# A change to a kernel

A Trainium2 kernel in Tile for eight cores. Each change is traced through the code before it is run; then its result is given, and at the end why.

## The inputs

From the reference program:

~~~python
kernel_name = 'mk_prb_d1_jaxref_r8_2837e1'
~~~

The reference program's inputs, by name, type and shape, before any split over the cores:

~~~text
L0_attn_hidden_states: bfloat16 [8, 512, 128]
L0_attn_Wq: bfloat16 [128, 128]
L0_attn_bq: bfloat16 [128]
L0_attn_Wk: bfloat16 [128, 128]
L0_attn_bk: bfloat16 [128]
L0_attn_Wv: bfloat16 [128, 128]
L0_attn_bv: bfloat16 [128]
L0_attn_Wo: bfloat16 [128, 128]
L0_attn_bo: bfloat16 [128]
L0_attn_Wpk: bfloat16 [128, 128]
L0_attn_bpk: bfloat16 [128]
L0_attn_Wpq: bfloat16 [128, 128]
L0_attn_bpq: bfloat16 [128]
L0_attn_rel_emb: bfloat16 [64, 128]
L0_attn_ln_g: bfloat16 [128]
L0_attn_ln_b: bfloat16 [128]
L0_ffn_router_w: bfloat16 [8, 128]
L0_ffn_w1_w: bfloat16 [8, 512, 128]
L0_ffn_w1_b: bfloat16 [8, 512]
L0_ffn_w2_w: bfloat16 [8, 128, 512]
L0_ffn_w2_b: bfloat16 [8, 128]
L0_ffn_wg_w: bfloat16 [8, 512, 128]
L0_ffn_wg_b: bfloat16 [8, 512]
~~~

## The kernel

This version passes the check below. Parts that the changes do not touch are left out, as marked.

~~~python
import ml_dtypes
import numpy as np
import concourse.bass as bass
from concourse import mybir
BF = mybir.dt.bfloat16
F32 = mybir.dt.float32
ACTF = mybir.ActivationFunctionType
ALU = mybir.AluOpType
AX = mybir.AxisListType
NH, HD, S, H = 16, 8, 512, 128
E, F = 8, 512
SCALE = float(1.0 / np.sqrt(np.float32(24.0)))
# ... lines 13 to 22 left out
UZ = 383
UY = 191
WZ = 368
WY = 176
GROUPS = [(0, 0), (0, 1), (1, 0), (1, 1)]
def make_consts():
# ... lines 29 to 31 left out
    parts["ident"] = np.eye(128)
    oh1 = np.zeros((128, UZ))
    for u in range(UZ):
        oh1[bucket(191 - u), u] = 1
    oh2 = np.zeros((128, UY))
    for u in range(UY):
        oh2[bucket(u - 95), u] = 1
    parts["oh1"] = oh1
    parts["oh2"] = oh2
    perm = np.zeros((128, 128))
    for i in range(128):
        perm[(i % 16) * 8 + i // 16, i] = 1
    parts["perm"] = perm
    n1 = 256 + UZ + UY
    for t in range(2):
        for rot in range(2):
# ... lines 48 to 51 left out
            for i in range(128):
                if h[i] // 8 == t:
                    base = ((h[i] % 8) * 16 + 32 * rot) % 128
# ... lines 55 to 58 left out
            parts["sel%d%d" % (t, rot)] = sel
            parts["r8%d%d" % (t, rot)] = r8
            parts["m63%d%d" % (t, rot)] = m63
            parts["m0%d%d" % (t, rot)] = m0
# ... lines 63 to 69 left out
        if r < 8:
            mm[i] = 1
        elif 9 <= r <= 11:
            s = r - 9
            mm[i] = (k // 32 == s)
            ind[i] = (x >= 32 * s + 96)
        elif 12 <= r <= 14:
            s = r - 11
            mm[i] = (k // 32 == s)
            ind[i] = (x < 32 * s - 64)
    parts["mmid"] = mm
    parts["ind"] = ind
    sz = np.zeros((128, 128))
    for j in range(4):
        sz[32 * j + 8, 32 * j: 32 * j + 32] = 1
    parts["selz"] = sz
    for gi, (t, par) in enumerate(GROUPS):
        so = np.zeros((128, 128))
        for j in range(4):
            for dd in range(8):
                so[8 * (8 * t + par + 2 * j) + dd, 32 * j + dd] = 1
        parts["selo%d" % gi] = so
    parts["dmask"] = (15 - p[:, None] // 8 == np.arange(16)[None, :]).astype(np.float64)
    off = {}
    cur = 0
    cols = []
    for n, a in parts.items():
        off[n] = (cur, a.shape[1])
        cur += a.shape[1]
        cols.append(a)
    cb = np.concatenate(cols, 1).astype(ml_dtypes.bfloat16)
    cf = np.zeros((128, 3), np.float32)
    for par in range(2):
        cf[:, par] = ((p // 16) % 2 == par)
    cf[:, 2] = (row == 8)
    return cb, off, cf, n1
def input_shard_spec():
    return {"L0_attn_hidden_states": (("core_a", "core_b", "hbm"), None, None)}
def ppos(c, q):
    if c == 0:
        return q + 64
    if c == 1:
        return q if q < 64 else (q + 704 if q < 320 else q + 256)
    if c == 2:
        return q + 1792 if q < 192 else (q + 1344 if q < 448 else q + 2048)
    return q + 1984
PIECES = [(0, 0, 512), (1, 0, 64), (1, 64, 320), (1, 320, 512), (2, 0, 192), (2, 192, 448), (2, 448, 512),
          (3, 0, 512)]
def kernel(tc, ins, outs):
    nc = tc.nc
    cbn, off, cfn, n1 = make_consts()
    cb_d = nc.inline_tensor(cbn, name="const_bf")
    cf_d = nc.inline_tensor(cfn, name="const_f32")
    g = {k.replace("L0_", ""): v for k, v in ins.items()}
    out = outs[0]
    with tc.sbuf_pool(name="sb", bufs=1) as sb, \
            tc.sbuf_pool(name="wk", bufs=3) as wk, \
            tc.sbuf_pool(name="pp", bufs=8) as pp, \
            tc.psum_pool(name="pu", bufs=3) as pu, \
            tc.psum_pool(name="pg", bufs=2) as pg, \
            tc.tile_pool(name="dr", bufs=1, space=bass.MemoryType.DRAM) as dr, \
            tc.manual_schedule():
        def T(shape, dt, name):
            return sb.tile(shape, dt, name=name, tag=name)
        def unit():
            return pu.tile([128, 2, 512], F32, name="unit", tag="unit")
        def bank(dt=F32, n=512):
            return pg.tile([128, n], dt, name="bank", tag="bank")
        rel = T([64, 128], BF, "rel")
        xt = T([128, 4, 128], BF, "xt")
        cb = T([128, cbn.shape[1]], BF, "cb")
        cf = T([128, 3], F32, "cf")
        lng = T([64, 128], BF, "lng")
        lnb = T([64, 128], BF, "lnb")
        W = {n: T([128, 128], BF, n) for n in ["Wq", "Wk", "Wpk", "Wpq", "Wv", "Wo"]}
        cols = T([128, 4], BF, "cols")
        rows = T([1, 3, 128], BF, "rows")
        rwn = T([8, 128], BF, "rwn")
        b2 = T([8, 128], BF, "b2")
        bn_ = T([32, 2, 128], BF, "bn")
# ... lines 150 to 167 stand in the diff
        nc.vector.memset(onesq[:], 1.0)
        epsc = T([128, 8], F32, "epsc")
        nc.vector.memset(epsc[:], -0.5)
        wT = {}
        def load_expert(e):
            for n in ("wg", "w1"):
                wT[n, e] = T([128, 1, 512], BF, "%sT%d" % (n, e))
                nc.sync.dma_start_transpose(wT[n, e][:], g["ffn_%s_w" % n][e])
            wT["w2", e] = T([128, 4, 128], BF, "w2T%d" % e)
            nc.sync.dma_start_transpose(wT["w2", e][:], g["ffn_w2_w"][e])
        def C(n, rows_=128):
            o, w = off[n]
            return cb[0:rows_, o:o + w]
        rst = T([64, 6], F32, "rst")
        rmv = T([64, 2], F32, "rmv")
        st = T([128, 4, 6], F32, "st")
        mv = T([128, 4, 2], F32, "mv")
        rve = T([64, 1], F32, "rve")
        ve = T([128, 4], F32, "ve")
        rrs = T([64, 1], F32, "rrs")
        rs = T([128, 4], F32, "rs")
        nc.vector.bn_stats(rst[:], rel[:])
        nc.vector.bn_aggr(rmv[:], rst[:])
        nc.vector.tensor_scalar(rve[:], rmv[:, 1:2], 1e-5, None, op0=ALU.add)
        nc.gpsimd.tensor_tensor(out=rrs[:], in0=rve[:], in1=epsc[0:64, 0:1], op=ALU.pow)
        for c in range(4):
            nc.vector.bn_stats(st[:, c, :], xt[:, c, :])
        for c in range(4):
# ... lines 196 to 205 stand in the diff
        nc.gpsimd.dma_start(out=rows[:, 2, :], in_=g["attn_bo"][None, :])
        V1 = T([128, 4, 16, 32], BF, "V1")
        nc.gpsimd.memset(V1[:], 1.0)
        NBK = 3
        BKs = [T([128, 32 * 32 + 16], BF, "BK%d" % i) for i in range(NBK)]
# ... lines 211 to 305 stand in the diff
        nc.tensor.matmul(pl[:, 32:40], lhsT=onesq[:], rhs=rwT, start=True, stop=True)
        lg = T([128, 5, 8], F32, "lg")
        nc.vector.tensor_copy(lg[:], pl[:, 0:40].rearrange("p (c e) -> p c e", c=5))
        mrs = T([128, 4], F32, "mrs")
        nc.vector.tensor_tensor(out=mrs[:], in0=mv[:, :, 0], in1=rs[:], op=ALU.mult)
        lg2 = T([128, 2, 4, 8], F32, "lg2")
        nc.vector.tensor_tensor(out=lg2[:, 0], in0=lg[:, 0:4, :], in1=rs[:, :, None].to_broadcast([128, 4, 8]),
# ... lines 313 to 352 stand in the diff
            for rot in range(2):
# ... lines 354 to 395 stand in the diff
            g1 = (32 * j + 32) % 128
            un = unit()
            def mm(o, c, v, rot, q0, q1, start):
                b = g1 if rot else g0
                nc.tensor.matmul(o, lhsT=KA[v, t, par][b:b + 32, 128 * c:128 * c + 128],
                                 rhs=QB[t, rot][b:b + 32, 64 + q0:64 + q1], start=start, stop=True,
                                 skip_group_check=True, tile_position=(b, 0))
            mm(un[:, 0, 0:320], 0, "low", 1, 192, 512, True)
            mm(un[:, 1, 192:512], 3, "up", 0, 0, 320, True)
            mm(un[:, 0, 320:512], 1, "low", 1, 320, 512, False)
            mm(un[:, 1, 0:192], 2, "up", 0, 0, 192, False)
            P = pp.tile([128, 2560], BF, name="P", tag="P")
            p = P[:]
            nc.scalar.activation(bass.AP(p.tensor, p.offset + 256, [list(p.ap[0]), [1536, 2], [1, 512]]), un[:],
                                 ACTF.Exp, scale=SCALE)
            return P
        def expand(gi, j, n):
            hh = 8 * GROUPS[gi][0] + GROUPS[gi][1] + 2 * j
            BQ = wk.tile([128, 16, 32], BF, name="BQ", tag="BQ")
            nc.vector.tensor_tensor(out=BQ[:], in0=BQc[:, hh, None, :].to_broadcast([128, 16, 32]),
                                    in1=C("dmask")[:, :, None].to_broadcast([128, 16, 32]), op=ALU.mult)
            BK = BKs[n % NBK]
            nc.gpsimd.tensor_tensor(out=BK[:, 0:1024].rearrange("p (a x) -> p a x", a=32)[:, :, 16:32],
                                    in0=BKc[:, hh, :, None].to_broadcast([128, 32, 16]),
                                    in1=C("dmask")[:, None, :].to_broadcast([128, 32, 16]), op=ALU.mult)
            return BQ, BK
        def mid(gi, j, BQ, BK, P):
            t, par = GROUPS[gi]
            g0 = 32 * j
            g1 = (32 * j + 32) % 128
            un = unit()
            def mm(o, c, v, rot, rhs, start):
                b = g1 if rot else g0
                nc.tensor.matmul(o, lhsT=KA[v, t, par][b:b + 32, 128 * c:128 * c + 128], rhs=rhs, start=start,
                                 stop=False, skip_group_check=True, tile_position=(b, 0))
            qa = QM[t, 0][g0:g0 + 32]
            qb = QM[t, 1][g1:g1 + 32]
            ba = QB[t, 0][g0:g0 + 32]
            bb = QB[t, 1][g1:g1 + 32]
            mm(un[:, 0, 0:64], 1, "up", 0, ba[:, 64:128], True)
            mm(un[:, 1, 448:512], 2, "low", 1, bb[:, 64 + 448:64 + 512], True)
            mm(un[:, 0, 64:128], 0, "mid0", 0, qa[:, 0, 64:128], False)
            mm(un[:, 1, 384:448], 3, "mid1", 1, qb[:, 3, 0:64], False)
            for c in range(3):
                mm(un[:, 0, 128 * c + 128:128 * c + 256], c + 1, "mid0", 0, qa[:, c + 1, :], False)
                mm(un[:, 1, 128 * c:128 * c + 128], c, "mid1", 1, qb[:, c, :], False)
            for o in range(-64, 192, 16):
                c0 = 1 if o < 0 else 0
                c1 = 3 if o >= 128 else 4
                b, col = (0, o + 64) if o < 64 else (1, o - 64)
                ov = un[:, b, :].rearrange("p (c x) -> p c x", c=4)[:, c0:c1, col:col + 16]
                a0 = 8 * c0 + o // 16
                n = c1 - c0
                rhs = BQ[:, :, a0:a0 + 8 * (n - 1) + 1:8].rearrange("p r c -> p c r")
                nc.tensor.matmul(ov, lhsT=Z[gi, j][:, 176 - o:176 - o + 128], rhs=rhs, start=False, stop=False,
                                 skip_group_check=True)
            for c in range(4):
                for i in range(2):
                    seq = []
                    for s in range(4):
                        lo = 32 * s - 64
                        lo = max(lo, 0) if c == 0 else lo
                        seq.append((s, 0, lo, 64))
                    for s in (3, 2, 1, 0):
                        hi = 32 * s + 96
                        hi = min(hi, 128) if c == 3 else hi
                        seq.append((s, 1, 64, hi))
                    for s, b, lo, hi in seq:
                        col = 128 * c + (lo + 64 if b == 0 else lo - 64)
                        y = lo - 32 * s - 16 * i + 80
                        a = 32 * (8 * c + 2 * s + i)
                        st_ = 16 if i == 0 else 0
                        nc.tensor.matmul(un[32 * s:32 * s + 32, b, col:col + hi - lo],
                                         lhsT=BK[:, a + st_:a + st_ + 32], rhs=ZZ[gi, j][:, y:y + hi - lo],
                                         start=False, stop=(i == 1), skip_group_check=True,
                                         tile_position=(0, 32 * s))
            p = P[:]
            nc.scalar.activation(bass.AP(p.tensor, p.offset, [list(p.ap[0]), [128, 2], [768, 4], [1, 128]]),
                                 un[:].rearrange("p b (c x) -> p b c x", c=4), ACTF.Exp, scale=SCALE)
        ctxT = {}
        def pv(gi, Ps):
            t, par = GROUPS[gi]
            pvb = bank()
            for c, q0, q1 in PIECES:
                for j in range(4):
                    h = 8 * t + par + 2 * j
                    a = ppos(c, q0)
                    nc.tensor.matmul(pvb[32 * j:32 * j + 32, q0:q1], lhsT=V1[:, c, h, :], rhs=Ps[j][:, a:a + q1 - q0],
                                     start=(c == 0), stop=(c == 3), skip_group_check=True, tile_position=(0, 32 * j))
            cz = wk.tile([128, 512], BF, name="cz", tag="cz")
            nc.vector.tensor_copy(cz[:], pvb[:])
            zb = bank()
            nc.tensor.matmul(zb[:], lhsT=C("selz"), rhs=cz[:], start=True, stop=True)
            rz = wk.tile([128, 512], F32, name="rz", tag="rz")
            nc.vector.reciprocal(rz[:], zb[:])
            ctxT[gi] = T([128, 4, 128], BF, "ctxT%d" % gi)
            nc.vector.tensor_tensor(out=ctxT[gi][:], in0=pvb[:].rearrange("p (x c) -> p c x", c=4),
                                    in1=rz[:].rearrange("p (x c) -> p c x", c=4), op=ALU.mult)
        acc = T([128, 4, 128], F32, "acc")
        def ffn_in(e, fc, hT):
            u = unit()
            nc.tensor.matmul(u[:, 0, :], lhsT=wT["wg", e][:, 0, 128 * fc:128 * fc + 128], rhs=xnT[:],
                             start=True, stop=True)
            nc.tensor.matmul(u[:, 1, :], lhsT=wT["w1", e][:, 0, 128 * fc:128 * fc + 128], rhs=xnT[:],
                             start=True, stop=True)
            y = wk.tile([128, 512], BF, name="y", tag="y")
            i = 4 * e + fc
# ... lines 503 to 509 stand in the diff
                for fc in range(4):
# ... lines 511 to 543 stand in the diff
            for fc in range(4):
# ... lines 545 to 621 stand in the diff
~~~

## The check

Each version is built for the chip and then run in the instruction-level simulator with its race detector on. The run must end, and the outputs must be finite and agree with the reference within bounds. A version can fail by a data race, a semaphore race, a deadlock, NaN or inf, wrong values, a read of memory that it has not written, or a refusal by the build. The simulator fills memory that was never written with NaN and refuses most reads of bytes that still belong to an earlier tile. Tile gives a tile its slot at its first write; tiles of one tag take their slots in the order in which the code first writes them, while other ready work may be reordered; a deadlock over slots is found when the kernel is built.

## Change 1, to the kernel above

~~~diff
--- before.py
+++ after.py
@@ -150,18 +150,15 @@
         nc.sync.dma_start(out=xt[:], in_=g["attn_hidden_states"][0].rearrange("(p c) d -> p c d", p=128))
         nc.scalar.dma_start(out=rel[:], in_=g["attn_rel_emb"][:, :])
         nc.sync.dma_start(out=cb[:, 0:n1], in_=cb_d[:, 0:n1])
+        nc.scalar.dma_start(out=W["Wk"][:], in_=g["attn_Wk"][:, :])
+        nc.gpsimd.dma_start(out=rwn[:], in_=g["ffn_router_w"][:, :])
+        nc.gpsimd.dma_start(out=bn_[:, 0, :], in_=g["ffn_wg_b"].rearrange("e (c p) -> (e c) p", p=128))
+        nc.gpsimd.dma_start(out=bn_[:, 1, :], in_=g["ffn_w1_b"].rearrange("e (c p) -> (e c) p", p=128))
+        nc.scalar.dma_start(out=W["Wq"][:], in_=g["attn_Wq"][:, :])
         nc.scalar.dma_start(out=lng[:], in_=g["attn_ln_g"][None, :].to_broadcast([64, 128]))
-        nc.sync.dma_start(out=W["Wk"][:], in_=g["attn_Wk"][:, :])
         nc.scalar.dma_start(out=lnb[:], in_=g["attn_ln_b"][None, :].to_broadcast([64, 128]))
-        nc.sync.dma_start(out=W["Wq"][:], in_=g["attn_Wq"][:, :])
         nc.scalar.dma_start(out=W["Wpk"][:], in_=g["attn_Wpk"][:, :])
         nc.scalar.dma_start(out=W["Wpq"][:], in_=g["attn_Wpq"][:, :])
-        nc.scalar.dma_start(out=cols[:, 0:1], in_=g["attn_bq"][:, None])
-        nc.scalar.dma_start(out=cols[:, 1:2], in_=g["attn_bk"][:, None])
-        nc.sync.dma_start(out=rows[:, 0, :], in_=g["attn_bpk"][None, :])
-        nc.sync.dma_start(out=rows[:, 1, :], in_=g["attn_bpq"][None, :])
-        nc.sync.dma_start(out=cb[:, n1:], in_=cb_d[:, n1:])
-        nc.sync.dma_start(out=cf[:], in_=cf_d[:, :])
         ones = T([1, 512], BF, "ones")
         nc.vector.memset(ones[:], 1.0)
         onesq = T([128, 128], BF, "onesq")
@@ -196,10 +193,12 @@
             nc.vector.bn_aggr(mv[:, c, :], st[:, c, :])
         nc.vector.tensor_scalar(ve[:], mv[:, :, 1], 1e-5, None, op0=ALU.add)
         nc.gpsimd.tensor_tensor(out=rs[:], in0=ve[:], in1=epsc[:, 0:4], op=ALU.pow)
-        nc.gpsimd.dma_start(out=rwn[:], in_=g["ffn_router_w"][:, :])
+        nc.gpsimd.dma_start(out=cols[:, 0:1], in_=g["attn_bq"][:, None])
+        nc.gpsimd.dma_start(out=cols[:, 1:2], in_=g["attn_bk"][:, None])
+        nc.gpsimd.dma_start(out=rows[:, 0, :], in_=g["attn_bpk"][None, :])
+        nc.gpsimd.dma_start(out=rows[:, 1, :], in_=g["attn_bpq"][None, :])
+        nc.gpsimd.dma_start(out=cf[:], in_=cf_d[:, :])
         nc.gpsimd.dma_start(out=W["Wv"][:], in_=g["attn_Wv"][:, :])
-        nc.gpsimd.dma_start(out=bn_[:, 0, :], in_=g["ffn_wg_b"].rearrange("e (c p) -> (e c) p", p=128))
-        nc.gpsimd.dma_start(out=bn_[:, 1, :], in_=g["ffn_w1_b"].rearrange("e (c p) -> (e c) p", p=128))
         nc.gpsimd.dma_start(out=b2[:], in_=g["ffn_w2_b"][:, :])
         nc.gpsimd.dma_start(out=W["Wo"][:], in_=g["attn_Wo"][:, :])
         nc.gpsimd.dma_start(out=cols[:, 2:3], in_=g["attn_bv"][:, None])
@@ -211,95 +210,46 @@
         for b in BKs:
             nc.gpsimd.memset(b[:], 0.0)
         load_expert(0)
+        nc.sync.dma_start(out=cb[:, n1:], in_=cb_d[:, n1:])
+        load_expert(1)
+        Wp = {}
+        for n in ("Wk", "Wq"):
+            Wp[n] = T([128, 128], BF, n + "p")
+            nc.scalar.copy(Wp[n][:].rearrange("c (d h) -> c h d", d=8), W[n][:].rearrange("c (h d) -> c h d", d=8))
         re0 = T([64, 128], F32, "re0")
         nc.vector.tensor_scalar(re0[:], rel[:], rmv[:, 0:1], rrs[:, 0:1], op0=ALU.subtract, op1=ALU.mult)
         nc.vector.tensor_tensor(out=re0[:], in0=re0[:], in1=lng[:], op=ALU.mult)
         reb = T([64, 128], BF, "reb")
         nc.vector.tensor_tensor(out=reb[:], in0=re0[:], in1=lnb[:], op=ALU.add)
-        pr = bank(BF, 1024)
-        nc.tensor.transpose(pr[:, 0:64], reb[:], C("ident", 64)[:, 0:64])
-        reT = T([128, 64], BF, "reT")
-        nc.scalar.copy(reT[:], pr[:, 0:64])
         xn = T([128, 4, 128], BF, "xn")
         for c in range(4):
             nc.vector.tensor_scalar(xn[:, c, :], xt[:, c, :], mv[:, c, 0:1], rs[:, c:c + 1],
                                     op0=ALU.subtract, op1=ALU.mult)
-        ppo = bank()
-        for i, n in enumerate(["Wpk", "Wpq"]):
-            o = ppo[0:64, 128 * i:128 * i + 128]
-            nc.tensor.matmul(o, lhsT=reT[:], rhs=W[n][:], start=True, stop=False)
-            nc.tensor.matmul(o, lhsT=ones[:, 0:64], rhs=rows[:, i, :], start=False, stop=True)
-        pos = T([64, 256], BF, "pos")
-        nc.scalar.copy(pos[:].rearrange("p (i d h) -> p i h d", i=2, d=8),
-                       ppo[0:64, 0:256].rearrange("p (i h d) -> p i h d", i=2, d=8))
+        pT2 = bank(BF, 1024)
+        for c in range(4):
+            nc.tensor.transpose(pT2[:, 128 * c:128 * c + 128], xt[:, c, :], C("ident"))
+        nc.tensor.transpose(pT2[:, 512:520], rwn[:], C("ident", 8)[:, 0:8])
+        nc.tensor.transpose(pT2[:, 520:552], bn_[:, 0, :], C("ident", 32)[:, 0:32])
+        nc.tensor.transpose(pT2[:, 552:584], bn_[:, 1, :], C("ident", 32)[:, 0:32])
         pT = bank(BF, 1024)
         for c in range(4):
             nc.tensor.transpose(pT[:, 128 * c:128 * c + 128], xn[:, c, :], C("ident"))
         xnT = T([128, 512], BF, "xnT")
         xnN = T([128, 512], BF, "xnN")
         xnP = xnN[:].rearrange("p (a r) -> p r a", r=16)
-        pe = unit()
-        nc.tensor.matmul(pe[:, 0, 0:UZ], lhsT=pos[:, 0:128], rhs=C("oh1", 64), start=True, stop=True)
-        nc.tensor.matmul(pe[:, 1, 0:UY], lhsT=pos[:, 128:256], rhs=C("oh2", 64), start=True, stop=True)
+        nc.vector.tensor_copy(xnT[:], pT[:, 0:512])
+        xTr = T([128, 584], BF, "xTr")
+        nc.scalar.copy(xTr[:], pT2[:, 0:584])
         nc.vector.tensor_copy(xnN[:].rearrange("q (p c) -> q p c", c=4),
                               pT[:, 0:512].rearrange("q (c p) -> q p c", c=4))
-        nc.vector.tensor_copy(xnT[:], pT[:, 0:512])
-        pE = T([128, UZ + UY], BF, "pE")
-        pkE = pE[:, 0:UZ]
-        pqE = pE[:, UZ:UZ + UY]
-        nc.scalar.copy(pkE, pe[:, 0, 0:UZ])
-        nc.vector.tensor_copy(pqE, pe[:, 1, 0:UY])
-        p_d = dr.tile([128, UZ + UY], BF, name="p_d", tag="p_d")
-        nc.sync.dma_start(out=p_d[:, :], in_=pE[:])
-        colf = T([128, 4], F32, "colf")
-        pcl = bank()
-        nc.tensor.matmul(pcl[:, 0:2], lhsT=C("perm"), rhs=cols[:, 0:2], start=True, stop=True)
-        nc.vector.tensor_copy(colf[:, 0:2], pcl[:, 0:2])
-        pcol = T([128, 2], F32, "pcol")
-        Wp = {}
-        for n in ("Wk", "Wq"):
-            Wp[n] = T([128, 128], BF, n + "p")
-            nc.gpsimd.tensor_copy(Wp[n][:].rearrange("c (d h) -> c h d", d=8),
-                                  W[n][:].rearrange("c (h d) -> c h d", d=8))
-        pqk = unit()
-        nc.tensor.matmul(pqk[:, 1, :], lhsT=Wp["Wk"][:], rhs=xnP, start=True, stop=True)
-        nc.tensor.matmul(pqk[:, 0, :], lhsT=Wp["Wq"][:], rhs=xnP, start=True, stop=True)
-        kp = T([128, 512], BF, "kp")
-        qp = T([128, 512], BF, "qp")
-        nc.scalar.activation(kp[:], pqk[:, 1, :], ACTF.Identity, bias=colf[:, 1:2])
-        nc.vector.tensor_scalar(qp[:], pqk[:, 0, :], colf[:, 0:1], None, op0=ALU.add)
-        q_d = dr.tile([16, 128, 32], BF, name="q_d", tag="q_d")
-        k_d = dr.tile([16, 128, 32], BF, name="k_d", tag="k_d")
-        nc.scalar.dma_start(out=bass.AP(k_d[:, :, :].tensor, 15 * 4096, [[32, 128], [-4096, 16], [1, 32]]), in_=kp[:].rearrange("p (r a) -> p r a", r=16))
-        nc.scalar.dma_start(out=bass.AP(q_d[:, :, :].tensor, 15 * 4096, [[32, 128], [-4096, 16], [1, 32]]), in_=qp[:].rearrange("p (r a) -> p r a", r=16))
-        nc.vector.tensor_copy(pcol[:, 0:1], pqE[:, UY - 1:UY])
-        nc.vector.tensor_copy(pcol[:, 1:2], pqE[:, 0:1])
-        BQc = T([128, 16, 32], BF, "BQc")
-        BKc = T([128, 16, 32], BF, "BKc")
-        Z, ZZ = {}, {}
-        def fetch_qk():
-            for dst, d in ((BKc, k_d), (BQc, q_d)):
-                nc.scalar.dma_start(out=dst[:].rearrange("p h a -> p (h a)"),
-                                    in_=d[:, :, :].rearrange("r (d h) a -> (r d) (h a)", d=8))
-        def fetch(gi, j, eng):
-            t, par = GROUPS[gi]
-            h = 8 * t + par + 2 * j
-            z = T([128, UZ + WY], BF, "Z%d" % h)
-            eng.dma_start(out=z[:], in_=bass.AP(p_d[:, :].tensor, h * (UZ + UY),
-                                                [[1, 16], [16 * (UZ + UY), 8], [1, UZ + WY]]))
-            Z[gi, j] = z
-            ZZ[gi, j] = z[:, UZ:UZ + WY]
-        pT2 = bank(BF, 1024)
-        for c in range(4):
-            nc.tensor.transpose(pT2[:, 128 * c:128 * c + 128], xt[:, c, :], C("ident"))
-        nc.tensor.transpose(pT2[:, 512:520], rwn[:], C("ident", 8)[:, 0:8])
-        nc.tensor.transpose(pT2[:, 520:552], bn_[:, 0, :], C("ident", 32)[:, 0:32])
-        nc.tensor.transpose(pT2[:, 552:584], bn_[:, 1, :], C("ident", 32)[:, 0:32])
-        xTr = T([128, 584], BF, "xTr")
-        nc.vector.tensor_copy(xTr[:], pT2[:, 0:584])
         rwT = xTr[:, 512:520]
         bgf = T([128, 64], F32, "bgf")
         nc.vector.tensor_copy(bgf[:], xTr[:, 520:584])
+        lgt = T([128, 4, 8], F32, "lgt")
+        mx = T([128, 4, 8], F32, "mx")
+        ex = T([128, 4, 8], F32, "ex")
+        gt = T([128, 4, 8], F32, "gt")
+        gtb = T([128, 4, 8], BF, "gtb")
         pl = bank()
         for c in range(4):
             nc.tensor.matmul(pl[:, 8 * c:8 * c + 8], lhsT=xTr[:, 128 * c:128 * c + 128], rhs=rwT, start=True, stop=True)
@@ -313,40 +263,106 @@
                                 op=ALU.mult)
         nc.vector.tensor_tensor(out=lg2[:, 1], in0=lg[:, 4:5, :].to_broadcast([128, 4, 8]),
                                 in1=mrs[:, :, None].to_broadcast([128, 4, 8]), op=ALU.mult)
-        lgt = T([128, 4, 8], F32, "lgt")
         nc.vector.tensor_tensor(out=lgt[:], in0=lg2[:, 0], in1=lg2[:, 1], op=ALU.subtract)
-        mx = T([128, 4, 8], F32, "mx")
         for c in range(4):
             nc.vector.max(mx[:, c, :], lgt[:, c, :])
-        ex = T([128, 4, 8], F32, "ex")
         nc.vector.tensor_tensor(out=ex[:], in0=lgt[:], in1=mx[:, :, 0:1].to_broadcast([128, 4, 8]), op=ALU.subtract)
         nc.scalar.activation(ex[:], ex[:], ACTF.Exp)
+        def gates():
+            sm = T([128, 4], F32, "sm")
+            nc.vector.reduce_sum(sm[:], ex[:], axis=AX.X)
+            nc.vector.reciprocal(sm[:], sm[:])
+            mk = T([128, 4, 8], F32, "mk")
+            nc.vector.tensor_tensor(out=mk[:], in0=lgt[:], in1=mx[:, :, 1:2].to_broadcast([128, 4, 8]), op=ALU.is_ge)
+            nc.vector.tensor_tensor(out=gt[:], in0=ex[:], in1=mk[:], op=ALU.mult)
+            nc.vector.tensor_tensor(out=gt[:], in0=gt[:], in1=sm[:, :, None].to_broadcast([128, 4, 8]), op=ALU.mult)
+            nc.vector.tensor_copy(gtb[:], gt[:])
+        pE = T([128, UZ + UY], BF, "pE")
+        pkE = pE[:, 0:UZ]
+        pqE = pE[:, UZ:UZ + UY]
+        p_d = dr.tile([128, UZ + UY], BF, name="p_d", tag="p_d")
+        pcol = T([128, 2], F32, "pcol")
+        reT = T([128, 64], BF, "reT")
+        pos = T([64, 256], BF, "pos")
+        def pos1():
+            pr = bank(BF, 1024)
+            nc.tensor.transpose(pr[:, 0:64], reb[:], C("ident", 64)[:, 0:64])
+            nc.scalar.copy(reT[:], pr[:, 0:64])
+        def pos2():
+            ppo = bank()
+            for i, n in enumerate(["Wpk", "Wpq"]):
+                o = ppo[0:64, 128 * i:128 * i + 128]
+                nc.tensor.matmul(o, lhsT=reT[:], rhs=W[n][:], start=True, stop=False)
+                nc.tensor.matmul(o, lhsT=ones[:, 0:64], rhs=rows[:, i, :], start=False, stop=True)
+            nc.scalar.copy(pos[:].rearrange("p (i d h) -> p i h d", i=2, d=8),
+                           ppo[0:64, 0:256].rearrange("p (i h d) -> p i h d", i=2, d=8))
+        def pos3():
+            pe = unit()
+            nc.tensor.matmul(pe[:, 0, 0:UZ], lhsT=pos[:, 0:128], rhs=C("oh1", 64), start=True, stop=True)
+            nc.tensor.matmul(pe[:, 1, 0:UY], lhsT=pos[:, 128:256], rhs=C("oh2", 64), start=True, stop=True)
+            nc.scalar.copy(pkE, pe[:, 0, 0:UZ])
+            nc.scalar.copy(pqE, pe[:, 1, 0:UY])
+            nc.sync.dma_start(out=p_d[:, :], in_=pE[:])
+            nc.vector.tensor_copy(pcol[:, 0:1], pqE[:, UY - 1:UY])
+            nc.vector.tensor_copy(pcol[:, 1:2], pqE[:, 0:1])
+        colf = T([128, 4], F32, "colf")
+        kp = T([128, 512], BF, "kp")
+        qp = T([128, 512], BF, "qp")
+        q_d = dr.tile([16, 128, 32], BF, name="q_d", tag="q_d")
+        k_d = dr.tile([16, 128, 32], BF, name="k_d", tag="k_d")
+        BQc = T([128, 16, 32], BF, "BQc")
+        BKc = T([128, 16, 32], BF, "BKc")
+        def kq1():
+            pcl = bank()
+            nc.tensor.matmul(pcl[:, 0:2], lhsT=C("perm"), rhs=cols[:, 0:2], start=True, stop=True)
+            nc.scalar.copy(colf[:, 0:2], pcl[:, 0:2])
+            pqk = unit()
+            nc.tensor.matmul(pqk[:, 1, :], lhsT=Wp["Wk"][:], rhs=xnP, start=True, stop=True)
+            nc.tensor.matmul(pqk[:, 0, :], lhsT=Wp["Wq"][:], rhs=xnP, start=True, stop=True)
+            nc.scalar.activation(kp[:], pqk[:, 1, :], ACTF.Identity, bias=colf[:, 1:2])
+            nc.scalar.activation(qp[:], pqk[:, 0, :], ACTF.Identity, bias=colf[:, 0:1])
+            for d, a in ((k_d, kp), (q_d, qp)):
+                nc.sync.dma_start(out=bass.AP(d[:, :, :].tensor, 15 * 4096, [[32, 128], [-4096, 16], [1, 32]]),
+                                  in_=a[:].rearrange("p (r a) -> p r a", r=16))
+        def fetch_qk():
+            for dst, d in ((BKc, k_d), (BQc, q_d)):
+                nc.sync.dma_start(out=dst[:].rearrange("p h a -> p (h a)"),
+                                  in_=d[:, :, :].rearrange("r (d h) a -> (r d) (h a)", d=8))
+        Z, ZZ = {}, {}
+        def fetch(gi, j, eng):
+            t, par = GROUPS[gi]
+            h = 8 * t + par + 2 * j
+            z = T([128, UZ + WY], BF, "Z%d" % h)
+            eng.dma_start(out=z[:], in_=bass.AP(p_d[:, :].tensor, h * (UZ + UY),
+                                                [[1, 16], [16 * (UZ + UY), 8], [1, UZ + WY]]))
+            Z[gi, j] = z
+            ZZ[gi, j] = z[:, UZ:UZ + WY]
         QB, QM, KA = {}, {}, {}
-        def prep_mm(t):
-            qn = qp[:].rearrange("p (r a) -> p a r", r=16)
-            kn = kp[:].rearrange("p (r a) -> p a r", r=16)
+        qn = qp[:].rearrange("p (r a) -> p a r", r=16)
+        kn = kp[:].rearrange("p (r a) -> p a r", r=16)
+        KB, EX, EV = {}, {}, {}
+        def prepA(t):
             pc = bank()
             for rot in range(2):
                 s = C("sel%d%d" % (t, rot))
                 nc.tensor.matmul(pc[:, 2 * rot:2 * rot + 1], lhsT=s, rhs=pkE[:, 0:1], start=True, stop=True)
                 nc.tensor.matmul(pc[:, 2 * rot + 1:2 * rot + 2], lhsT=s, rhs=pkE[:, UZ - 1:UZ], start=True, stop=True)
-            kb = T([128, 4], F32, "kb%d" % t)
-            nc.vector.tensor_copy(kb[:], pc[:, 0:4])
-            exm = {}
+            KB[t] = T([128, 4], F32, "kb%d" % t)
+            nc.scalar.copy(KB[t][:], pc[:, 0:4])
             for v, rot in (("up", 0), ("low", 1)):
                 e_ = T([128, 128], BF, "ex%s%d" % (v, t))
                 nc.vector.scalar_tensor_tensor(out=e_[:], in0=C("r8%d%d" % (t, rot)),
                                                scalar=pcol[:, (1 - rot):(2 - rot)],
                                                in1=C("sel%d%d" % (t, rot)), op0=ALU.mult, op1=ALU.add)
-                exm[v] = e_
+                EX[t, v] = e_
             for rot in range(2):
                 e_ = T([128, 128], BF, "exm%d%d" % (t, rot))
                 nc.vector.scalar_tensor_tensor(out=e_[:], in0=C("m63%d%d" % (t, rot)), scalar=pcol[:, 0:1],
                                                in1=C("sel%d%d" % (t, rot)), op0=ALU.mult, op1=ALU.add)
                 nc.vector.scalar_tensor_tensor(out=e_[:], in0=C("m0%d%d" % (t, rot)), scalar=pcol[:, 1:2], in1=e_[:],
                                                op0=ALU.mult, op1=ALU.add)
-                exm["mid%d" % rot] = e_
-            mul = {"p": kb}
+                EX[t, "mid%d" % rot] = e_
+        def prepB(t):
             ku = unit()
             nc.tensor.matmul(ku[:, 0, :], lhsT=C("sel%d0" % t), rhs=qn, start=True, stop=True)
             nc.tensor.matmul(ku[:, 1, :], lhsT=C("sel%d1" % t), rhs=qn, start=True, stop=True)
@@ -354,42 +370,42 @@
                 qb = T([128, 640], BF, "QB%d%d" % (t, rot))
                 nc.gpsimd.memset(qb[:, 0:64], 0.0)
                 nc.gpsimd.memset(qb[:, 576:640], 0.0)
-                if t == 0 and rot == 0:
-                    nc.scalar.activation(qb[:, 64:576], ku[:, rot, :], ACTF.Identity, bias=cf[:, 2:3])
-                else:
-                    nc.vector.tensor_scalar(qb[:, 64:576], ku[:, rot, :], cf[:, 2:3], None, op0=ALU.add)
+                nc.scalar.activation(qb[:, 64:576], ku[:, rot, :], ACTF.Identity, bias=cf[:, 2:3])
                 QB[t, rot] = qb
-            kl = unit()
-            nc.tensor.matmul(kl[:, 0, :], lhsT=exm["low"][:], rhs=kn, start=True, stop=True)
-            nc.tensor.matmul(kl[:, 1, :], lhsT=exm["up"][:], rhs=kn, start=True, stop=True)
-            ev = {}
-            ev["low"] = T([128, 512], BF, "kal%d" % t)
-            ev["up"] = T([128, 512], BF, "kau%d" % t)
-            if t == 0:
-                nc.scalar.activation(ev["low"][:], kl[:, 0, :], ACTF.Identity, bias=kb[:, 2:3])
-                nc.scalar.activation(ev["up"][:], kl[:, 1, :], ACTF.Identity, bias=kb[:, 1:2])
-            else:
-                nc.vector.tensor_scalar(ev["low"][:], kl[:, 0, :], kb[:, 2:3], None, op0=ALU.add)
-                nc.vector.tensor_scalar(ev["up"][:], kl[:, 1, :], kb[:, 1:2], None, op0=ALU.add)
-            km = unit()
-            nc.tensor.matmul(km[:, 0, :], lhsT=exm["mid0"][:], rhs=kn, start=True, stop=True)
-            nc.tensor.matmul(km[:, 1, :], lhsT=exm["mid1"][:], rhs=kn, start=True, stop=True)
-            for rot in range(2):
                 qm = T([128, 4, 128], BF, "QM%d%d" % (t, rot))
-                nc.vector.tensor_tensor(
-                    out=qm[:], in0=QB[t, rot][:, 128 * rot:128 * rot + 512].rearrange("p (c x) -> p c x", c=4),
+                nc.gpsimd.tensor_tensor(
+                    out=qm[:], in0=qb[:, 128 * rot:128 * rot + 512].rearrange("p (c x) -> p c x", c=4),
                     in1=C("ind")[:, None, 128 * rot:128 * rot + 128].to_broadcast([128, 4, 128]), op=ALU.add)
                 QM[t, rot] = qm
+        def prepC(t):
+            kl = unit()
+            nc.tensor.matmul(kl[:, 0, :], lhsT=EX[t, "low"][:], rhs=kn, start=True, stop=True)
+            nc.tensor.matmul(kl[:, 1, :], lhsT=EX[t, "up"][:], rhs=kn, start=True, stop=True)
+            for i, v in enumerate(("low", "up")):
+                EV[t, v] = T([128, 512], BF, "ka%s%d" % (v, t))
+                b = KB[t][:, 2:3] if v == "low" else KB[t][:, 1:2]
+                nc.scalar.activation(EV[t, v][:], kl[:, i, :], ACTF.Identity, bias=b)
+        def prepD(t):
+            km = unit()
+            nc.tensor.matmul(km[:, 0, :], lhsT=EX[t, "mid0"][:], rhs=kn, start=True, stop=True)
+            nc.tensor.matmul(km[:, 1, :], lhsT=EX[t, "mid1"][:], rhs=kn, start=True, stop=True)
+            for rot in range(2):
                 e_ = T([128, 512], BF, "kam%d%d" % (t, rot))
                 nc.vector.tensor_tensor(out=e_[:].rearrange("p (c k) -> p c k", c=4),
                                         in0=km[:, rot, :].rearrange("p (c k) -> p c k", c=4),
                                         in1=C("mmid")[:, None, :].to_broadcast([128, 4, 128]), op=ALU.mult)
-                ev["mid%d" % rot] = e_
-            for par in range(2):
-                for v in ("low", "up", "mid0", "mid1"):
-                    kk = T([128, 512], BF, "KA%s%d%d" % (v, t, par))
-                    nc.vector.tensor_scalar(kk[:], ev[v][:], cf[:, par:par + 1], None, op0=ALU.mult)
-                    KA[v, t, par] = kk
+                EV[t, "mid%d" % rot] = e_
+        def prepE(t, par):
+            for v in ("low", "up", "mid0", "mid1"):
+                kk = T([128, 512], BF, "KA%s%d%d" % (v, t, par))
+                nc.gpsimd.tensor_scalar(kk[:], EV[t, v][:], cf[:, par:par + 1], 1.0, op0=ALU.mult, op1=ALU.mult)
+                KA[v, t, par] = kk
+        def values():
+            pv_ = bank()
+            for c in range(4):
+                nc.tensor.matmul(pv_[:, 128 * c:128 * c + 128], lhsT=xnN[:, 128 * c:128 * c + 128],
+                                 rhs=W["Wv"][:], start=True, stop=True)
+            nc.scalar.copy(V1[:, :, :, 0:8], pv_[:].rearrange("p (c h d) -> p c h d", c=4, h=16))
         def far(gi, j):
             t, par = GROUPS[gi]
             g0 = 32 * j
@@ -503,7 +519,7 @@
             nc.scalar.activation(y[:], u[:, 0, :], ACTF.Gelu, bias=bgf[:, i:i + 1])
             nc.vector.scalar_tensor_tensor(out=hT[:, fc, :], in0=u[:, 1, :], scalar=bgf[:, 32 + i:33 + i], in1=y[:],
                                            op0=ALU.add, op1=ALU.mult)
-        def ffn_out(e, hT, half=None):
+        def ffn_out(e, hT, last=None):
             pe_ = bank()
             cs = range(4)
             for c in cs:
@@ -511,33 +527,74 @@
                     nc.tensor.matmul(pe_[:, 128 * c:128 * c + 128], lhsT=hT[:, fc, 128 * c:128 * c + 128],
                                      rhs=wT["w2", e][:, fc, :], start=(fc == 0), stop=(fc == 3),
                                      skip_group_check=True)
-            ys = wk.tile([128, 4, 128], F32, name="ys", tag="ys")
+            if last:
+                for c in cs:
+                    nc.vector.scalar_tensor_tensor(out=last[c // 2][:, c % 2, :], in0=pe_[:, 128 * c:128 * c + 128],
+                                                   scalar=gt[:, c, e:e + 1], in1=acc[:, c, :],
+                                                   op0=ALU.mult, op1=ALU.add)
+                return
+            ys = wk.tile([128, 2, 128], F32, name="ys", tag="ys")
             for c in cs:
-                nc.scalar.activation(ys[:, c, :], pe_[:, 128 * c:128 * c + 128], ACTF.Copy, scale=gt[:, c, e:e + 1])
-            nc.gpsimd.tensor_tensor(out=acc[:], in0=acc[:], in1=ys[:], op=ALU.add)
+                if c < 2:
+                    nc.vector.scalar_tensor_tensor(out=acc[:, c, :], in0=pe_[:, 128 * c:128 * c + 128],
+                                                   scalar=gt[:, c, e:e + 1], in1=acc[:, c, :],
+                                                   op0=ALU.mult, op1=ALU.add)
+                else:
+                    nc.scalar.activation(ys[:, c - 2, :], pe_[:, 128 * c:128 * c + 128], ACTF.Copy,
+                                         scale=gt[:, c, e:e + 1])
+            nc.gpsimd.tensor_tensor(out=acc[:, 2:4, :], in0=acc[:, 2:4, :], in1=ys[:], op=ALU.add)
         def new_h():
             return wk.tile([128, 4, 512], BF, name="hT", tag="hT")
-        fetch_qk()
-        for j in range(4):
-            fetch(0, j, nc.sync)
-        prep_mm(0)
-        load_expert(1)
-        sm = T([128, 4], F32, "sm")
-        nc.vector.reduce_sum(sm[:], ex[:], axis=AX.X)
-        nc.vector.reciprocal(sm[:], sm[:])
-        mk = T([128, 4, 8], F32, "mk")
-        nc.vector.tensor_tensor(out=mk[:], in0=lgt[:], in1=mx[:, :, 1:2].to_broadcast([128, 4, 8]), op=ALU.is_ge)
-        gt = T([128, 4, 8], F32, "gt")
-        nc.vector.tensor_tensor(out=gt[:], in0=ex[:], in1=mk[:], op=ALU.mult)
-        nc.vector.tensor_tensor(out=gt[:], in0=gt[:], in1=sm[:, :, None].to_broadcast([128, 4, 8]), op=ALU.mult)
-        gtb = T([128, 4, 8], BF, "gtb")
-        nc.vector.tensor_copy(gtb[:], gt[:])
-        pv_ = bank()
-        for c in range(4):
-            nc.tensor.matmul(pv_[:, 128 * c:128 * c + 128], lhsT=xnN[:, 128 * c:128 * c + 128],
-                             rhs=W["Wv"][:], start=True, stop=True)
-        nc.vector.tensor_copy(V1[:, :, :, 0:8], pv_[:].rearrange("p (c h d) -> p c h d", c=4, h=16))
-        E_PRE = 1
+        def acc0():
+            pgt = bank(BF, 1024)
+            for c in range(4):
+                nc.tensor.transpose(pgt[0:8, 128 * c:128 * c + 128], gtb[:, c, :], C("ident"))
+            gT = T([8, 512], BF, "gT")
+            nc.vector.tensor_copy(gT[:], pgt[0:8, 0:512])
+            pb2 = bank()
+            for c in range(4):
+                nc.tensor.matmul(pb2[:, 128 * c:128 * c + 128], lhsT=gT[:, 128 * c:128 * c + 128], rhs=b2[:],
+                                 start=True, stop=True)
+            nc.vector.tensor_tensor(out=acc[:], in0=pb2[:].rearrange("p (c d) -> p c d", c=4), in1=xt[:], op=ALU.add)
+        WoE = T([128, 4, 128], BF, "WoE")
+        brow = T([1, 128], BF, "brow")
+        def outproj0():
+            pw = bank()
+            for gi in range(4):
+                nc.tensor.matmul(pw[:, 128 * gi:128 * gi + 128], lhsT=C("selo%d" % gi), rhs=W["Wo"][:],
+                                 start=True, stop=True)
+            nc.scalar.copy(WoE[:], pw[:].rearrange("p (g d) -> p g d", g=4))
+            pb = bank()
+            nc.tensor.matmul(pb[0:1, 0:128], lhsT=cols[:, 2:3], rhs=W["Wo"][:], start=True, stop=False)
+            nc.tensor.matmul(pb[0:1, 0:128], lhsT=ones[:, 0:1], rhs=rows[:, 2, :], start=False, stop=True)
+            nc.scalar.copy(brow[:], pb[0:1, 0:128])
+        def outproj():
+            po = bank()
+            for c in range(4):
+                o = po[:, 128 * c:128 * c + 128]
+                nc.tensor.matmul(o, lhsT=ones[:, 0:128], rhs=brow[:], start=True, stop=False, skip_group_check=True)
+                for gi in range(4):
+                    nc.tensor.matmul(o, lhsT=ctxT[gi][:, c, :], rhs=WoE[:, gi, :], start=False, stop=(gi == 3),
+                                     skip_group_check=True)
+            nc.vector.tensor_tensor(out=acc[:], in0=po[:].rearrange("p (c d) -> p c d", c=4), in1=acc[:], op=ALU.add)
+        def zfetch(gi):
+            for j in range(4):
+                fetch(gi, j, nc.sync)
+        E_PRE = 6
+        side = {
+            0: [pos1, pos2, gates, pos3],
+            1: [kq1, acc0, lambda: prepA(0), lambda: prepB(0)],
+            2: [lambda: prepC(0), lambda: prepD(0), lambda: prepE(0, 0), values],
+            3: [lambda: prepA(1), lambda: prepB(1), lambda: prepC(1), lambda: prepD(1)],
+            4: [outproj0, lambda: prepE(0, 1), None, None],
+            5: [None, None, lambda: prepE(1, 0), lambda: prepE(1, 1)],
+        }
+        loads = {0: [lambda: load_expert(2)],
+                 1: [fetch_qk, lambda: zfetch(0), lambda: load_expert(3)],
+                 2: [lambda: load_expert(4), lambda: zfetch(1)],
+                 3: [lambda: load_expert(5), lambda: zfetch(2)],
+                 4: [lambda: load_expert(6), lambda: zfetch(3)],
+                 5: [lambda: load_expert(7)]}
         pend = None
         for e in range(E_PRE):
             hT = new_h()
@@ -545,77 +602,46 @@
                 ffn_in(e, fc, hT)
                 if fc == 1 and pend:
                     ffn_out(*pend)
+                f = side[e][fc]
+                if f:
+                    f()
+            for f in loads[e]:
+                f()
             pend = (e, hT)
-        for gi in range(1, 4):
-            for j in range(4):
-                fetch(gi, j, nc.sync)
-            load_expert(2 * gi)
-            load_expert(2 * gi + 1)
         seq = [(gi, j) for gi in range(4) for j in range(4)]
+        exq = {0: expand(*seq[0], 0), 1: expand(*seq[1], 1)}
+        ffn_out(*pend)
         Pt = {}
         Pt[0] = far(*seq[0])
         Pt[1] = far(*seq[1])
-        exq = {0: expand(*seq[0], 0), 1: expand(*seq[1], 1)}
         for n, (gi, j) in enumerate(seq):
-            if n == 1:
-                ffn_out(*pend) if False else None
             mid(gi, j, *exq.pop(n), Pt[n])
             if n + 2 < 16:
                 exq[n + 2] = expand(*seq[n + 2], n + 2)
                 Pt[n + 2] = far(*seq[n + 2])
-            if n == 2:
-                prep_mm(1)
             if n % 4 == 1 and n > 4:
                 pv(gi - 1, [Pt[4 * (gi - 1) + k_] for k_ in range(4)])
-        pgt = bank(BF, 1024)
-        for c in range(4):
-            nc.tensor.transpose(pgt[0:8, 128 * c:128 * c + 128], gtb[:, c, :], C("ident"))
-        gT = T([8, 512], BF, "gT")
-        nc.vector.tensor_copy(gT[:], pgt[0:8, 0:512])
-        pb2 = bank()
-        for c in range(4):
-            nc.tensor.matmul(pb2[:, 128 * c:128 * c + 128], lhsT=gT[:, 128 * c:128 * c + 128], rhs=b2[:],
-                             start=True, stop=True)
-        nc.vector.tensor_tensor(out=acc[:], in0=pb2[:].rearrange("p (c d) -> p c d", c=4), in1=xt[:], op=ALU.add)
+        mine = [T([128, 2, 128], BF, "mine%d" % i) for i in range(2)]
+        pend = None
         for e in range(E_PRE, E):
             hT = new_h()
             for fc in range(4):
                 ffn_in(e, fc, hT)
-                if fc == 1:
+                if fc == 1 and pend:
                     ffn_out(*pend)
                 if e == E_PRE and fc == 0:
                     pv(3, [Pt[12 + k_] for k_ in range(4)])
+                if e == E_PRE + 1 and fc == 2:
+                    outproj()
             pend = (e, hT)
-            if e == E_PRE + 1:
-                WoE = []
-                pw = bank()
-                for gi in range(4):
-                    nc.tensor.matmul(pw[:, 128 * gi:128 * gi + 128], lhsT=C("selo%d" % gi), rhs=W["Wo"][:],
-                                     start=True, stop=True)
-                WoE = T([128, 4, 128], BF, "WoE")
-                nc.vector.tensor_copy(WoE[:], pw[:].rearrange("p (g d) -> p g d", g=4))
-                pb = bank()
-                nc.tensor.matmul(pb[0:1, 0:128], lhsT=cols[:, 2:3], rhs=W["Wo"][:], start=True, stop=False)
-                nc.tensor.matmul(pb[0:1, 0:128], lhsT=ones[:, 0:1], rhs=rows[:, 2, :], start=False, stop=True)
-                brow = T([1, 128], BF, "brow")
-                nc.vector.tensor_copy(brow[:], pb[0:1, 0:128])
-            if e == E_PRE + 2:
-                po = bank()
-                for c in range(4):
-                    o = po[:, 128 * c:128 * c + 128]
-                    nc.tensor.matmul(o, lhsT=ones[:, 0:128], rhs=brow[:], start=True, stop=False, skip_group_check=True)
-                    for gi in range(4):
-                        nc.tensor.matmul(o, lhsT=ctxT[gi][:, c, :], rhs=WoE[:, gi, :], start=False, stop=(gi == 3),
-                                         skip_group_check=True)
-                att = T([128, 4, 128], F32, "att")
-                nc.vector.tensor_copy(att[:], po[:].rearrange("p (c d) -> p c d", c=4))
-                nc.gpsimd.tensor_tensor(out=acc[:], in0=acc[:], in1=att[:], op=ALU.add)
-        ffn_out(*pend)
-        mine = T([128, 512], BF, "mine")
-        nc.vector.tensor_copy(mine[:], acc[:].rearrange("p c d -> p (c d)"))
-        every = T([128, 8, 512], BF, "every")
-        with tc.collective(replica_groups=[list(range(8))], shared_outs=[every[:]], sems=1) as cc:
-            (recv,) = cc.sems
-            cc.remote_dma_broadcast_einops(every[:], mine[:], remote_sem=recv, repeat="R p f -> S p R f")
-            cc.wait_inc(recv, 16, acquire=[every[:]])
-        nc.sync.dma_start(out=out.rearrange("b (p c) d -> p b (c d)", p=128), in_=every[:])
+        ffn_out(*pend, last=mine)
+        every = [T([128, 8, 256], BF, "every%d" % i) for i in range(2)]
+        ov = out.rearrange("b (p c) d -> p b (c d)", p=128)
+        with tc.collective(replica_groups=[list(range(8))], shared_outs=[e_[:] for e_ in every], sems=2) as cc:
+            for i in range(2):
+                cc.remote_dma_broadcast_einops(every[i][:], mine[i][:].rearrange("p c d -> p (c d)"),
+                                               remote_sem=cc.sems[i], repeat="R p f -> S p R f")
+            for i in range(2):
+                cc.wait_inc(cc.sems[i], 16, acquire=[every[i][:]])
+        for i in range(2):
+            (nc.sync if i == 0 else nc.scalar).dma_start(out=ov[:, :, 256 * i:256 * i + 256], in_=every[i][:])
~~~

### Trace

1. The diff, hunk by hunk.
 - Hunk 1: start-up DMAs change queue. `Wk` and `Wq` go to scalar; `rwn` and `bn_` move earlier on gpsimd; the loads of `cols`, `rows`, `cf` and `cb[:, n1:]` leave this place.
 - Hunk 2: `cols[:,0:2]`, `rows[:,0:2]` and `cf` are loaded on gpsimd after the `pow`.
 - Hunk 3: `cb[:, n1:]` goes on sync after expert 0, then `load_expert(1)`. `Wp` is copied on ScalarE. `pT2` and `pT` (tag bank) are built first; the position and q/k work moves into functions.
 - Hunk 4: gates, `pos1..3`, `kq1`, `fetch`, `prepA`.
 - Hunk 5: `prepB..E` and `values`; some work moves to GpSimd.
 - Hunk 6: `ffn_out` accumulates into `acc` directly for chunks 0-1, through `ys` of [128,2,128] for chunks 2-3, and takes `last`.
 - Hunk 7: `acc0`, `outproj0`, `outproj`, `E_PRE = 6`, and the `side` and `loads` tables.
 - Hunk 8: the pre-attention loop runs `side` and `loads`; the tail writes two `mine` halves, with two semaphores and two `every` tiles.

2. Moved loads. `rows[:, 0:2]` is first read in `pos2`, `cols[:, 0:2]` in `kq1`, `cf` in `prepB`, `cb[:, n1:]` in `prepA`. All four DMAs are traced earlier under the same tile names. `n1 = 256 + UZ + UY` = 256 + 383 + 191 = 830 covers ident, oh1, oh2 and perm (128 + 383 + 191 + 128), so the early reads of `C("ident")`, `C("oh1", 64)` and `C("perm")` touch only the first DMA's columns. These reads have writers.

3. Tag bank, two slots of 2 KiB. `pT2` takes slot 0 and `pT` slot 1. `pl` is the third and needs `pT2` released, which follows `nc.scalar.copy(xTr[:], pT2[:, 0:584])`. That copy depends only on transposes already issued. `pr` follows `pT`, whose readers are `xnT` and `xnN`. In `pv`, `pvb` and `zb` coexist, exactly two, and no third bank is first written before `ctxT` reads `pvb`. In `acc0`, `pgt` is read by `gT` before `pb2` is read. No cycle over slots appears.

4. Tag unit, three slots of two banks. In each expert step `ffn_in` writes one unit, read by the Gelu and the VectorE op, and each side function adds at most one unit whose readers follow directly. In trip e=0 the order is u0, (pos1), u1, (pos2), u2, gates, u3, pos3's `pe`; the fourth waits for the readers of the first. Six banks plus two make the eight of PSUM.

5. Operand legality. `qm` on GpSimd reads `qb` and `cb`, both SBUF. `prepE` on GpSimd reads `EV` and `cf`, both SBUF. `prepD` stays on VectorE with one PSUM input, as the Trainium skill requires of a VectorE instruction (a second PSUM input reads as zeros). `ffn_out` on VectorE has `pe_` in PSUM and `acc` in SBUF. ScalarE reads PSUM in the new copies, which is allowed. Nothing here is refused.

6. Moved names in attention. Is every `KA` written before use? `prepE(0,0)` is side[2][2], `prepE(0,1)` side[4][1], `prepE(1,0)` and `prepE(1,1)` side[5]; `far` begins after the loop. `Z[gi,j]` comes from `zfetch(0..3)` in loads 1 to 4, after `pos3` writes `p_d` in trip 0. `fetch_qk` in loads[1] follows `kq1` at side[1][0]. `V1[..., 0:8]` is written by `values` at side[2][3]. Each is in place.

7. Expert gates and `acc`. `gt` is written in `gates` at side[0][2]; the first `ffn_out` runs in trip e=1, so `gt` is present. Who writes `acc` before that `ffn_out` reads it? `acc = T([128, 4, 128], F32, "acc")` is only an allocation. The only initialising write is in `acc0`: `nc.vector.tensor_tensor(out=acc[:], in0=pb2..., in1=xt[:], op=ALU.add)`. The former version ran this block before its first `ffn_out`, after the attention loop.

8. Running the loop by hand. Its body is `ffn_in(e, fc, hT)`, then `if fc == 1 and pend: ffn_out(*pend)`, then `f = side[e][fc]` and `f()`.
 - e=0: `pend` is None, so fc=1 skips `ffn_out`; side runs pos1, pos2, gates, pos3. At the end `pend = (0, hT)`.
 - e=1, fc=0: `ffn_in`, then `kq1`.
 - e=1, fc=1: `ffn_in`; `pend` is set, so `ffn_out(0, hT)` is issued; only then `side[1][1]`, which is `acc0`.

 So `ffn_out(0)` precedes `acc0` in program order. Its first VectorE operation is `scalar_tensor_tensor(out=acc[:, 0, :], in0=pe_[:, 0:128], scalar=gt[:, 0, 0:1], in1=acc[:, 0, :])`. It reads 512 bytes per partition of `acc` that nothing has written. Chunk 1 is the same, and GpSimd then reads `acc[:, 2:4, :]`, also unwritten.

9. Could dependence tracking reverse the two? `acc0` overwrites what `ffn_out(0)` reads and writes, so tracked order keeps `acc0` after it. No memset of `acc` stands anywhere in the changed lines, and `manual_schedule` gives no reason to hoist `acc0`. The read of unwritten memory holds on every schedule.

10. What follows the read. The products are NaN because unwritten memory is filled with NaN. `acc0` then overwrites all four chunks with bias plus residual, which removes the NaN and also expert 0's contribution. Trips e=2 to 5 add experts 1 to 4, and later steps 5 to 7. If nothing stopped earlier, the output would be finite but short of one gated expert.

11. Tail. `ffn_out(7, last=mine)` writes `mine[c // 2][:, c % 2, :]`, so chunks 0-1 go to half 0 and 2-3 to half 1, 256 columns each, matching `ov[:, :, 256 * i:256 * i + 256]`. Each half has its own `cc.sems[i]` and a wait of 16. `outproj` at e=7, fc=2 follows `pv(3)` at e=6, fc=0. No fault is found here.

12. Weighing. The certain fault is the `acc` read in trip e=1, fc=1, ahead of its only initialising write. It is met in the simulator at that read, before the output comparison. Its consequences would be labelled NaN on the way, or a lost expert at the end. The forecast is a refusal for reading memory that was never written, with NaN as the nearest alternative label.

Verdict before the run: it reads memory that it has not written, or goes out of bounds (chance of passing: 3 in 100).

### Result

The version read memory that it had not written, or went out of bounds.

~~~text
concourse.bass_interp.WorkerFailure: Worker process crashed during simulation: 1 (exit code 1), 2 (exit code 1), 3 (exit code 1), 4 (exit code 1), 5 (exit code 1), 6 (exit code 1), 7 (exit code 1), 8 (exit code 1)
Worker 1 raised RuntimeError: Attempt to read data for sbuf tensor acc_273 (id: 70) accessed memory that's uninitialized
(The other workers' errors are in this exception's `raised`, and on stderr.)
~~~

## Trying a fix

Steps 7 and 8 found this fault: `acc_273` is the tile `acc`, read in workers 1 to 8 by the first `ffn_out` while `acc0` is still ahead. A repair can put `acc0` before it; swapping it with `kq1` does, without dropping expert 0.

~~~diff
--- before.py
+++ after.py
@@ -584,5 +584,5 @@
         side = {
             0: [pos1, pos2, gates, pos3],
-            1: [kq1, acc0, lambda: prepA(0), lambda: prepB(0)],
+            1: [acc0, kq1, lambda: prepA(0), lambda: prepB(0)],
             2: [lambda: prepC(0), lambda: prepD(0), lambda: prepE(0, 0), values],
             3: [lambda: prepA(1), lambda: prepB(1), lambda: prepC(1), lambda: prepD(1)],
~~~

`acc0` now runs after `ffn_in(1, 0, hT)`, before `ffn_out(0)`; `gtb` comes from `gates` in trip 0. `kq1` still precedes `prepB(0)` and `fetch_qk`. In tag bank the order becomes `pgt`, `pb2`, `pe_`, `pcl`, each with readers that need no later bank. No SBUF is added. The first fault may have hidden one in attention or in the two-part broadcast, but their names and counts trace cleanly, so a pass is likely. Chance of passing: 87 in 100.

The patched version passed the check.

The run confirms the swap: the patched version passes the check, though it was not run on a chip. It cures the fault with no wait or memset added to the code. It gives up the place of `kq1`, now issued one step later, behind `ffn_out(0)`. `side[0][3]`, after `gates`, could also hold `acc0` if `pos3` moved to `side[1][0]`; that was not tried. "read in workers 1 to 8" goes too far: the `RuntimeError` text is printed for "Worker 1" alone.

## Why change 1 failed

The rule comes from the statement of the check: a version can fail by a read of memory that it has not written. Before the change the block now called `acc0` stood after the attention loop, ahead of every `ffn_out` that ran. A chip would be harmed as well (not run): `acc0` writes over all of `acc`, so expert 0's gated contribution is lost on all four chunks. That follows from the code.

The trace in hindsight. The forecast was right. Step 8 decided it, by issuing `ffn_out(0)` before `acc0` in trip e=1; step 9 added that dependence keeps them in that order, and the result settles that nothing hoisted the write.

Step 10 is false in "The products are NaN": `pe_` times `gt` is finite, and only the sum with the unwritten `acc` would be NaN; the simulator refused the read instead.

Step 1 is false in "Hunk 6: `ffn_out` accumulates into `acc` directly": hunk 6 changes only the signature to `last=None`, and the accumulation stands in hunk 7.

Step 2 is false in "All four DMAs": the four ranges are filled by six, as `rows[:, 0:2]` and `cols[:, 0:2]` take two each; all six are issued before their readers.

These numbers recount: 830 columns, 512 bytes per chunk, six plus two banks, experts 1 to 4 in trips 2 to 5. The patched version's pass shows that the check finds no second fault behind the first. Step 9's remark on `manual_schedule` rests on a guess.

To carry over. When a change moves an accumulator's initialising write into a table of side steps and lets accumulating calls run in the same loop, run the loop to the first accumulating call and check that the step holding the only initialising write is issued earlier, counting the order of calls within one trip.
